# Combine-and-first-layernorm stage: the residual x and the output bias move from the tensor engine to row-layout adds on the vector and Pool engines

A Trainium2 kernel in raw Bass, reviewed for correctness before it was run.

## The reference

~~~python
import numpy as np
import jax
import jax.numpy as jnp
def _softmax(x, axis=-1):
    return jax.nn.softmax(x, axis=axis)
def _gelu(x):
    return jax.nn.gelu(x, approximate=True)
def _silu(x):
    return jax.nn.silu(x)
def _sigmoid(x):
    return jax.nn.sigmoid(x)
def _layernorm(x, axis=-1, eps=1e-05):
    m = jnp.mean(x, axis=axis, keepdims=True)
    v = jnp.var(x, axis=axis, keepdims=True)
    return (x - m) / jnp.sqrt(v + eps)
def _scatter_add(tgt, idx, src, axis=0):
    return tgt.at[idx].add(src)
def _segment_sum(src, seg, n):
    return jax.ops.segment_sum(src, seg, n)
kernel_name = 'mk_gnn_resnorm_d2_gnn_r8_0943e0'
def setup_inputs(seed: int=0):
    np.random.seed(seed)
    _w = jnp.asarray
    def _rec_inputs():
        import jax
        import jax.numpy as jnp
        _gk = jax.random.key(seed)
        x = -0.000202 + 1 * jax.random.normal(jax.random.fold_in(_gk, 1), (12500, 64), jnp.float32)
        src = jax.random.randint(jax.random.fold_in(_gk, 2), (200000,), 0, 12500, jnp.int32)
        dst = jax.random.randint(jax.random.fold_in(_gk, 3), (200000,), 0, 12500, jnp.int32)
        _o = jnp.argsort(dst, stable=True)
        src = src[_o]
        dst = dst[_o]
        edge_attr_32 = 0.000155561 + 1.00019 * jax.random.normal(jax.random.fold_in(_gk, 12), (200000, 32), jnp.float32)
        return (x, src, dst, edge_attr_32)
    x, src, dst, edge_attr_32 = _rec_inputs()
    def _L0_gnn_setup():
        import jax, jax.numpy as jnp
        import numpy as np
        N_NODES = 12500
        N_EDGES = 150000
        N_FEAT = 64
        N_EDGE_FEAT = 32
        HIDDENS = 128
        N_TARGETS = 64
        def _glorot(key, fan_in, fan_out):
            lim = 1.0 / np.sqrt(fan_in)
            return jax.random.uniform(key, (fan_in, fan_out), jnp.float32, -lim, lim)
        def _mlp(h, W1, b1, W2, b2):
            h = jax.nn.leaky_relu(h @ W1 + b1, negative_slope=0.01)
            return h @ W2 + b2
        key = jax.random.key(seed)
        ks = jax.random.split(key, 20)
        inp = {'x': jax.random.normal(ks[0], (N_NODES, N_FEAT), jnp.float32), 'edge_index': jax.random.randint(ks[1], (2, N_EDGES), 0, N_NODES, jnp.int32), 'edge_attr': jax.random.normal(ks[2], (N_EDGES, N_EDGE_FEAT), jnp.float32), 'u': jax.random.normal(ks[3], (1,), jnp.float32), 'batch': jnp.zeros((N_NODES,), jnp.int32)}
        din = N_FEAT + N_EDGE_FEAT
        inp['W1f'] = _glorot(ks[4], din, HIDDENS)
        inp['b1f'] = jnp.zeros((HIDDENS,), jnp.float32)
        inp['W2f'] = _glorot(ks[5], HIDDENS, N_TARGETS)
        inp['b2f'] = jnp.zeros((N_TARGETS,), jnp.float32)
        inp['W1p'] = _glorot(ks[6], din, HIDDENS)
        inp['b1p'] = jnp.zeros((HIDDENS,), jnp.float32)
        inp['W2p'] = _glorot(ks[7], HIDDENS, N_TARGETS)
        inp['b2p'] = jnp.zeros((N_TARGETS,), jnp.float32)
        inp['Wc1'] = _glorot(ks[8], 2 * N_TARGETS, HIDDENS)
        inp['bc1'] = jnp.zeros((HIDDENS,), jnp.float32)
        inp['Wc2'] = _glorot(ks[9], HIDDENS, N_TARGETS)
        inp['bc2'] = jnp.zeros((N_TARGETS,), jnp.float32)
        return inp
    _L0_gnn_all = _L0_gnn_setup()
    _L0_gnn_in = {k: v for k, v in _L0_gnn_all.items() if k in ('u', 'W1f', 'b1f', 'W2f', 'b2f', 'W1p', 'b1p', 'W2p', 'b2p', 'Wc1', 'bc1', 'Wc2', 'bc2')}
    del _L0_gnn_all
    def _L1_gnn_setup():
        import jax, jax.numpy as jnp
        import numpy as np
        N_NODES = 12500
        N_EDGES = 200000
        IN_DIM = 64
        HID = 64
        EPS = 1e-12
        def _sage_layer(x, src, dst, deg_inv, Wl, bl, Wr):
            n = x.shape[0]
            agg = jax.ops.segment_sum(x[src], dst, num_segments=n) * deg_inv
            h = agg @ Wl.T + bl + x @ Wr.T
            norm = jnp.maximum(jnp.linalg.norm(h, axis=-1, keepdims=True), EPS)
            return jax.nn.relu(h / norm)
        key = jax.random.key(seed)
        ks = jax.random.split(key, 8)
        x = jax.random.normal(ks[0], (N_NODES, IN_DIM), dtype=jnp.float32)
        edge_index = jax.random.randint(ks[1], (2, N_EDGES), 0, N_NODES, dtype=jnp.int64)
        s = 1.0 / np.sqrt(IN_DIM)
        Wl0 = jax.random.uniform(ks[2], (HID, IN_DIM), jnp.float32, -s, s)
        bl0 = jnp.zeros((HID,), jnp.float32)
        Wr0 = jax.random.uniform(ks[3], (HID, IN_DIM), jnp.float32, -s, s)
        sh = 1.0 / np.sqrt(HID)
        Wl1 = jax.random.uniform(ks[4], (HID, HID), jnp.float32, -sh, sh)
        bl1 = jnp.zeros((HID,), jnp.float32)
        Wr1 = jax.random.uniform(ks[5], (HID, HID), jnp.float32, -sh, sh)
        return {'x': x, 'edge_index': edge_index, 'Wl0': Wl0, 'bl0': bl0, 'Wr0': Wr0, 'Wl1': Wl1, 'bl1': bl1, 'Wr1': Wr1}
    _L1_gnn_all = _L1_gnn_setup()
    _L1_gnn_in = {k: v for k, v in _L1_gnn_all.items() if k in ('Wl0', 'bl0', 'Wr0', 'Wl1', 'bl1', 'Wr1')}
    del _L1_gnn_all
    return {'x': x, 'src': src, 'dst': dst, 'edge_attr_32': edge_attr_32, 'L0_gnn_u': _L0_gnn_in['u'], 'L0_gnn_W1f': _L0_gnn_in['W1f'], 'L0_gnn_b1f': _L0_gnn_in['b1f'], 'L0_gnn_W2f': _L0_gnn_in['W2f'], 'L0_gnn_b2f': _L0_gnn_in['b2f'], 'L0_gnn_W1p': _L0_gnn_in['W1p'], 'L0_gnn_b1p': _L0_gnn_in['b1p'], 'L0_gnn_W2p': _L0_gnn_in['W2p'], 'L0_gnn_b2p': _L0_gnn_in['b2p'], 'L0_gnn_Wc1': _L0_gnn_in['Wc1'], 'L0_gnn_bc1': _L0_gnn_in['bc1'], 'L0_gnn_Wc2': _L0_gnn_in['Wc2'], 'L0_gnn_bc2': _L0_gnn_in['bc2'], 'L1_gnn_Wl0': _L1_gnn_in['Wl0'], 'L1_gnn_bl0': _L1_gnn_in['bl0'], 'L1_gnn_Wr0': _L1_gnn_in['Wr0'], 'L1_gnn_Wl1': _L1_gnn_in['Wl1'], 'L1_gnn_bl1': _L1_gnn_in['bl1'], 'L1_gnn_Wr1': _L1_gnn_in['Wr1']}
def reference(x, src, dst, edge_attr_32, L0_gnn_u, L0_gnn_W1f, L0_gnn_b1f, L0_gnn_W2f, L0_gnn_b2f, L0_gnn_W1p, L0_gnn_b1p, L0_gnn_W2p, L0_gnn_b2p, L0_gnn_Wc1, L0_gnn_bc1, L0_gnn_Wc2, L0_gnn_bc2, L1_gnn_Wl0, L1_gnn_bl0, L1_gnn_Wr0, L1_gnn_Wl1, L1_gnn_bl1, L1_gnn_Wr1):
    import jax
    import jax.numpy as jnp
    def _L0_gnn_ref(x, edge_index, edge_attr, u, batch, W1f, b1f, W2f, b2f, W1p, b1p, W2p, b2p, Wc1, bc1, Wc2, bc2):
        import jax, jax.numpy as jnp
        import numpy as np
        N_NODES = 12500
        N_EDGES = 150000
        N_FEAT = 64
        N_EDGE_FEAT = 32
        HIDDENS = 128
        N_TARGETS = 64
        def _glorot(key, fan_in, fan_out):
            lim = 1.0 / np.sqrt(fan_in)
            return jax.random.uniform(key, (fan_in, fan_out), jnp.float32, -lim, lim)
        def _mlp(h, W1, b1, W2, b2):
            h = jax.nn.leaky_relu(h @ W1 + b1, negative_slope=0.01)
            return h @ W2 + b2
        n_nodes = x.shape[0]
        n1, n2 = (edge_index[0], edge_index[1])
        future_in = jnp.concatenate([x[n2], edge_attr], axis=1)
        future_out = _mlp(future_in, W1f, b1f, W2f, b2f)
        future_agg = jax.ops.segment_sum(future_out, n1, num_segments=n_nodes)
        past_in = jnp.concatenate([x[n1], edge_attr], axis=1)
        past_out = _mlp(past_in, W1p, b1p, W2p, b2p)
        past_sum = jax.ops.segment_sum(past_out, n2, num_segments=n_nodes)
        counts = jax.ops.segment_sum(jnp.ones((past_out.shape[0],), x.dtype), n2, num_segments=n_nodes)
        past_agg = past_sum / jnp.maximum(counts, 1.0)[:, None]
        flow = jnp.concatenate([past_agg, future_agg], axis=1)
        out = _mlp(flow, Wc1, bc1, Wc2, bc2)
        return out + x
    def _L1_gnn_ref(x, edge_index, Wl0, bl0, Wr0, Wl1, bl1, Wr1):
        import jax, jax.numpy as jnp
        import numpy as np
        N_NODES = 12500
        N_EDGES = 200000
        IN_DIM = 64
        HID = 64
        EPS = 1e-12
        def _sage_layer(x, src, dst, deg_inv, Wl, bl, Wr):
            n = x.shape[0]
            agg = jax.ops.segment_sum(x[src], dst, num_segments=n) * deg_inv
            h = agg @ Wl.T + bl + x @ Wr.T
            norm = jnp.maximum(jnp.linalg.norm(h, axis=-1, keepdims=True), EPS)
            return jax.nn.relu(h / norm)
        src, dst = (edge_index[0], edge_index[1])
        deg = jax.ops.segment_sum(jnp.ones((src.shape[0],), x.dtype), dst, num_segments=x.shape[0])
        deg_inv = (1.0 / jnp.maximum(deg, 1.0))[:, None]
        h = _sage_layer(x, src, dst, deg_inv, Wl0, bl0, Wr0)
        h = _sage_layer(h, src, dst, deg_inv, Wl1, bl1, Wr1)
        return h
    edge_index = jnp.stack([src, dst])
    batch0 = jnp.zeros((12500,), jnp.int32)
    x = _layernorm(x + _L0_gnn_ref(x, edge_index, edge_attr_32, L0_gnn_u, batch0, L0_gnn_W1f, L0_gnn_b1f, L0_gnn_W2f, L0_gnn_b2f, L0_gnn_W1p, L0_gnn_b1p, L0_gnn_W2p, L0_gnn_b2p, L0_gnn_Wc1, L0_gnn_bc1, L0_gnn_Wc2, L0_gnn_bc2), axis=-1)
    x = _layernorm(x + _L1_gnn_ref(x, edge_index, L1_gnn_Wl0, L1_gnn_bl0, L1_gnn_Wr0, L1_gnn_Wl1, L1_gnn_bl1, L1_gnn_Wr1), axis=-1)
    return x
_drawn_inputs = setup_inputs
def setup_inputs(seed=0):
    import zlib
    import numpy as np
    out = dict(_drawn_inputs(seed))
    spreads = {'L0_gnn_b1f': (0.0, 0.1),
     'L0_gnn_b2f': (0.0, 0.1),
     'L0_gnn_b1p': (0.0, 0.8),
     'L0_gnn_b2p': (0.0, 0.8),
     'L0_gnn_bc1': (0.0, 0.358),
     'L0_gnn_bc2': (0.0, 0.1),
     'L1_gnn_bl0': (0.0, 0.8),
     'L1_gnn_bl1': (0.0, 0.1)}
    factors = {'L0_gnn_W1p': 8.0, 'L0_gnn_W2p': 3.815, 'L1_gnn_Wl0': 4.344}
    for name, (base, spread) in spreads.items():
        noise = np.random.default_rng([zlib.crc32(name.encode()), seed]).standard_normal(out[name].shape)
        drawn = base * np.exp(spread * noise) if base else spread * noise
        out[name] = jnp.asarray(drawn.astype(out[name].dtype))
    for name, factor in factors.items():
        out[name] = (out[name] * factor).astype(out[name].dtype)
    return out
~~~

## The kernel before

This version passed the check below.

Parts that the change does not touch are left out, as marked.

~~~python
from contextlib import ExitStack
import concourse.bass as bass
from concourse import mybir
F32 = mybir.dt.float32
I32 = mybir.dt.int32
F16 = mybir.dt.float16
BF16 = mybir.dt.bfloat16
ALU = mybir.AluOpType
ACT = mybir.ActivationFunctionType
AX_X = mybir.AxisListType.X
P = 128
N = 12500
E = 200000
D = 64
DE = 32
H = 128
TILES = 4
GROUP = TILES * P
GROUPS = -(-E // GROUP)
LAST = E - GROUP
OVERLAP = (GROUPS - 1) * GROUP - LAST
PAIRS = (GROUPS - 1) // 2
W = 64
NW = N + W
BLOCKS = -(-N // P)
NP = BLOCKS * P
SBG = 15
SBS = 16
PEG = SBG * SBS
SPAN = 512
NA = N + SPAN
POOLG = 10
AHEAD = 4
INDEXED = 40
TABLE = PEG + SBS * POOLG
RANKED = PEG // 2
XB = 7
XPCS = 3
RING = 7
AR = 2
LEAD = 8
DR = 14
PW = XPCS * 64
STEPS = SBS * BLOCKS
CHUNKED = STEPS // RING
MID = 4
CH = 500
CP, CQ = 125, 4
CHUNKS = N // CH
NB = 3
ROWS = 12800
PARTS = 4
ZCOLS = ROWS * D // P // PARTS
ZREP = 4
XPARTS = 5
XC = CHUNKS // XPARTS
HALF = NW // 2
XFIRST = 6
LOADS = [98, 98, 98, GROUPS - 3 * 98]
EPS_LN = 1e-5
EPS_NORM = 1e-12
SLOPE = 0.01
def build(nc, x, src, dst, ea, W1f, b1f, W2f, b2f, W1p, b1p, W2p, b2p, Wc1, bc1, Wc2, bc2,
          Wl0, bl0, Wr0, Wl1, bl1, Wr1, out):
    future = [nc.dram_tensor(f"future{q}", [ROWS, D], F32).ap() for q in range(TILES)]
    xT = nc.dram_tensor("xT", [D, NW], F32).ap()
    x1 = nc.dram_tensor("x1", [N + P, D], F32).ap()
    h1 = nc.dram_tensor("h1", [N + P, D], F32).ap()
    invT = nc.dram_tensor("invT", [D, N], F32).ap()
    blkrow = nc.dram_tensor("blkrow", [PEG, GROUP], F16).ap()
    lanes = nc.dram_tensor("lanes", [SBS, BLOCKS, P], F16).ap()
    ctx = ExitStack()
    with ctx:
        def sb(name, shape, dt=F32):
            return ctx.enter_context(nc.sbuf_tensor(name, shape, dt))
        stage = [ExitStack()]
        def tmp(name, shape, dt=F32):
            return stage[0].enter_context(nc.sbuf_tensor(name, shape, dt))
        stage_sems = []
        def tsem(name):
            stage_sems.append(stage[0].enter_context(nc.semaphore(name)))
# ... lines 82 to 92 left out
        def ps(name, shape):
            return ctx.enter_context(nc.psum_tensor(name, shape, F32))
        def sem(name):
            return ctx.enter_context(nc.semaphore(name))
# ... lines 97 to 116 left out
        w2f = sb("w2f", [H, D])
        w2p = sb("w2p", [H, D])
        b2frow = sb("b2frow", [P, D])
        b2pcol = sb("b2pcol", [D, 1])
        wc1 = sb("wc1", [2 * D, H])
        bc1col = sb("bc1col", [H, 1])
        wc2 = sb("wc2", [H, D])
        bc2col = sb("bc2col", [D, 1])
        wc2c = sb("wc2c", [H, D])
        xc = sb("xc", [D + 1, D])
        wlr = sb("wlr", [D, 2, 2 * D])
        wlrT = sb("wlrT", [2 * D, 2, D])
        blrow = sb("blrow", [CP, 2, D])
        inv = sb("inv", [CP, CHUNKS, CQ])
        src_i = sb("src_i", [P, TABLE + POOLG, TILES], I32)
        rel = sb("rel", [P, TABLE, TILES])
        base0 = sb("base0", [1, TABLE])
        base = sb("base", [1, TABLE])
        base_i = sb("base_i", [1, TABLE], I32)
# ... lines 136 to 155 left out
        WEIGHTS = [
# ... lines 157 to 162 left out
        ]
        def natural(t):
            return t.rearrange("k (p q) -> k q p", q=CQ)
        def slots(t):
# ... lines 167 to 207 left out
        with nc.Block() as block:
            @block.sync
            def _(sp):
# ... lines 211 to 220 left out
                for i in range(XPARTS):
                    own = slice(i * XC * CH, (i + 1) * XC * CH)
                    sp.wait_ge(sA_T, (i + 1) * XC)
                    sp.dma_start(xT[:, own], xT_all[:, own]).then_inc(sA_xT[i], 16)
            @block.gpsimd
            def _(pool):
# ... lines 227 to 245 left out
                def clear_table(q):
                    part = future[q].rearrange("(h p r) d -> h p (r d)", h=PARTS, p=P)
                    for h in range(PARTS):
                        pool.dma_start(part[h].rearrange("p (k n) -> p k n", k=ZREP),
                                       zero[:, :].unsqueeze(1).to_broadcast([P, ZREP, ZCOLS // ZREP])).then_inc(sA_zeroed, 16)
                pool.wait_ge(sA_zero, 1)
                pool.dma_start(xT[:, N:NW], zero[0:D, 0:W]).then_inc(sA_pad, 16)
                pool.wait_ge(s_iota, 6)
                for t in (x1, h1):
# ... lines 255 to 265 left out
                for i in range(XPARTS):
                    pool.wait_ge(sA_xT[i], 16)
                    pool.memset(cnt[:, i * XC * CH:(i + 1) * XC * CH], 0.0).then_inc(s_clear, 1)
                pool.memset(cnt[:, N:NW], 0.0).then_inc(s_clear, 1)
                pool.wait_ge(sA_pad, 48)
            @block.scalar
            def _(act):
# ... lines 273 to 281 left out
                for c in range(CHUNKS):
                    act.wait_ge(sA_t, c + 1)
                    act.copy(natural(xT_all[:, c * CH:(c + 1) * CH]), slots(bank[c % 2][0:D, 0:CH])).then_inc(sA_T, 1)
            @block.tensor
            def _(pe):
# ... lines 287 to 319 left out
                pe.wait_ge(s_off, 1)
                pe.matmul(bank[4][:, 0:PEG], triu[0:1, :], off[:, :], start=True, stop=True).then_inc(s_offb, 1)
                pe.wait_ge(s_weights, 16 * len(WEIGHTS))
                for k in range(4):
                    pe.transpose(bank[6][0:D, k * D:(k + 1) * D], wlr[:, k // 2, (k % 2) * D:(k % 2 + 1) * D],
                                 ident[0:D, 0:D])
                pe.transpose(bank[6][0:D, 2 * H:3 * H], wc2[:, :], ident[:, :]).then_inc(s_wt, 1)
                pe.wait_ge(s_wtc, 1)
                pe.wait_ge(s_centre, 1)
                pe.matmul(bank[7][:, 0:D], wc2T[:, :], centre[:, :], start=True, stop=True)
                pe.matmul(bank[7][0:1, D:2 * D], bc2col[:, :], centre[:, :], start=True, stop=True).then_inc(s_wc, 1)
            @block.vector
            def _(dve):
                dve.memset(w1pe[0:W, :], 0.0).then_inc(s_pad, 1)
                dve.wait_ge(s_idx[0], 16 * 5)
                for p0, p1, c0, c1 in parts:
                    dve.tensor_copy(dst_f[p0:p1, c0:c1, :], dst_g[p0:p1, c0:c1, :]).then_inc(s_float, 1)
                dve.wait_ge(s_float, 2)
                for p0, p1, c0, c1 in parts:
                    dve.tensor_reduce(low[p0:p1, c0:c1], dst_f[p0:p1, c0:c1, :], AX_X, ALU.min).then_inc(s_ext, 1)
                    dve.tensor_reduce(high[p0:p1, c0:c1], dst_f[p0:p1, c0:c1, :], AX_X, ALU.max).then_inc(s_ext, 1)
                dve.wait_ge(s_ext, 4)
                for c in range(4):
                    dve.tensor_scalar(dst_f[0:LOADS[c], c, :], dst_f[0:LOADS[c], c, :], low[0:LOADS[c], c:c + 1],
                                      None, ALU.subtract).then_inc(s_rel, 1)
                for p0, p1, c0, c1 in parts:
                    dve.tensor_tensor(span[p0:p1, c0:c1], high[p0:p1, c0:c1], low[p0:p1, c0:c1],
                                      ALU.subtract).then_inc(s_rel, 1)
                dve.wait_ge(s_idx[1], 16 * 5)
                dve.tensor_single_scalar(blk_i[:, :, :], src_g[:, 0:3, :], 7, ALU.logical_shift_right).then_inc(s_blki, 1)
                dve.wait_ge(s_blki, 1)
                dve.tensor_copy(blk16[:, :, :], blk_i[:, :, :]).then_inc(s_blk16, 1)
                for p0, p1, c0, c1 in parts:
                    dve.tensor_copy(src_f[p0:p1, c0:c1, :], src_g[p0:p1, c0:c1, :]).then_inc(s_float, 1)
                dve.wait_ge(s_float, 4)
                dve.wait_ge(s_const, 7)
                dve.tensor_tensor(centre[:, :], ident[0:D, 0:D], mean[:, :], ALU.subtract).then_inc(s_centre, 1)
                dve.wait_ge(s_centre, 1)
                dve.tensor_scalar(xc[0:D, :], centre[:, :], 2.0, None, ALU.mult)
                k = 0
                g0 = 0
                for c, size in enumerate(LOADS):
                    for to in (rel, src_i):
                        dve.wait_ge(s_turn, k + 1)
                        t = bank[2 + k % 2][:, 0:TILES * size].rearrange("p (q g) -> p q g", q=TILES)
                        dve.tensor_copy(to[:, g0:g0 + size, :].rearrange("p g q -> p q g"), t).then_inc(s_turned, 1)
                        k += 1
                    g0 += size
# ... lines 368 to 380 left out
                dve.memset(base0[:, GROUPS:TABLE], 0.0)
                dve.tensor_copy(base0[:, 0:GROUPS], bank[4][0:1, 0:GROUPS]).then_inc(s_turned, 1)
                dve.tensor_copy(spans[:, :], bank[5][0:1, 0:GROUPS]).then_inc(s_row, 1)
                dve.wait_ge(s_row, 1)
                dve.tensor_reduce(widest[:, :], spans[:, :], AX_X, ALU.max).then_inc(s_row, 1)
                dve.wait_ge(s_row, 2)
                dve.tensor_copy(widest_i[:, :], widest[:, :]).then_inc(s_row, 1)
# ... lines 388 to 394 left out
                dve.tensor_tensor(off[:, :].rearrange("a (s g) -> a s g", s=SBS), first,
                                  first[:, :, 0:1].to_broadcast([1, SBS, SBG]), ALU.subtract).then_inc(s_off, 1)
                dve.tensor_single_scalar(part_i[:, :, :], src_i[:, 0:PEG, :], 7, ALU.logical_shift_right).then_inc(s_key, 1)
                dve.tensor_single_scalar(part_k[:, :, :], src_i[:, 0:PEG, :], P - 1, ALU.bitwise_and).then_inc(s_key, 1)
# ... lines 399 to 403 left out
                dve.wait_ge(s_key, 4)
                dve.tensor_scalar(bad[:, :, :], drel[:, :, :], float(SPAN), 200.0, ALU.is_ge, ALU.mult).then_inc(s_key, 1)
                dve.tensor_scalar(keys[:, :, 2, :], drel[:, :, :], 1.0, 600.0, ALU.add, ALU.min)
                dve.wait_ge(s_key, 5)
                dve.scalar_tensor_tensor(out=keys[:, :, 0, :], in0=bad[:, :, :], scalar=1.0, in1=part_i[:, :, :],
                                         op0=ALU.add, op1=ALU.add)
                dve.wait_ge(s_wt, 1)
                dve.tensor_copy(wc2T[:, :], bank[6][0:D, 2 * H:3 * H]).then_inc(s_wtc, 1)
                turned = bank[6][0:D, 0:4 * D].rearrange("p (l a d) -> p l a d", l=2, a=2)
                dve.tensor_copy(wlrT[0:D, :, :], turned[:, :, 0, :])
                dve.tensor_copy(wlrT[D:2 * D, :, :], turned[:, :, 1, :])
                dve.wait_ge(s_wc, 1)
                dve.tensor_copy(wc2c[:, :], bank[7][:, 0:D])
                dve.tensor_copy(xc[D:D + 1, :], bank[7][0:1, D:2 * D])
                dve.wait_ge(sA_t, CHUNKS)
                dve.memset(acc[:, HALF:NA], 0.0)
        next_stage()
        rounds = nc.values_load(rounds_i[0:1, 0:1], min_val=1, max_val=N // W + 1)
        srcm = tmp("srcm", [P, GROUPS, TILES])
        comb = tmp("comb", [P, 2, TILES, W + DE])
        xwin = tmp("xwin", [D, 2, W])
        wwin = tmp("wwin", [W + DE + 1, 2, H])
        gbuf = tmp("gbuf", [P, 2, TILES, D])
# ... lines 427 to 454 left out
        def esem(name):
            edge_sems.append(stage[0].enter_context(nc.semaphore(name)))
# ... lines 457 to 533 left out
        with nc.Fori(0, rounds) as r:
            with nc.Block() as block:
                @block.sync
                def _(sp):
# ... lines 538 to 541 left out
                    def step(g, pair, b, early, ranked):
                        if ranked(0):
                            if not early:
                                sp.wait_ge(s_member, g - 1)
                            row_g = blkrow[g:g + 1, :] if isinstance(g, int) else blkrow[bass.DynSlice(g, 1), :]
                            sp.dma_start(blkb[:, b, :], row_g.to_broadcast([BLOCKS, GROUP])).then_inc(s_blk[b], 16)
                        if not early:
                            sp.wait_ge(s_T, g - 1)
# ... lines 550 to 554 left out
                        sp.sem_inc(s_sp_open, 1)
                        sp.dma_start(xwin[:, b, :], xT[:, bass.DynSlice(at, W)]).then_inc(s_win[b], 16)
                    over_groups(sp, step)
                @block.gpsimd
# ... lines 559 to 596 left out
                def _(dve):
                    for b in range(2):
                        dve.tensor_copy(gidx[:, b, :], src_i[:, b, :]).then_inc(s_gidx, 1)
                    windows(dve, s_prep)
                    dve.tensor_scalar(inwin, rel[:, 0:GROUPS, :], window[:, 0:1], None, ALU.subtract).then_inc(s_prep, 1)
                    dve.memset(meta[:, :, :, :], 0.0).then_inc(s_meta, 1)
                    dve.memset(carry[:, :], 0.0)
# ... lines 604 to 606 left out
                    dve.scalar_tensor_tensor(out=inwin, in0=inwin, scalar=float(W), in1=srcm[:, :, :],
                                             op0=ALU.is_lt, op1=ALU.mult).then_inc(s_prep, 1)
                    dve.wait_ge(s_prep, 4)
                    dve.tensor_scalar(srcm[:, :, :], src_i[:, 0:GROUPS, :], dump[:, 0:1], None, ALU.subtract).then_inc(s_prep, 1)
# ... lines 611 to 667 left out
                    def places(k):
# ... lines 669 to 682 left out
                        for q in range(TILES):
                            for c in range(2):
                                dve.tensor_scalar(value[:, q, c, :], iota16[:, 0:BLOCKS], keyf[:, 0, q:q + 1],
                                                  keyf[:, c + 1, q:q + 1], ALU.is_equal, ALU.mult).then_inc(s_place, 1)
                    meta_v = meta[:, :, :, :].rearrange("p s c b -> p (s c b)")
                    def keep_places(k):
# ... lines 689 to 728 left out
                def _(act):
                    def summed(g, b):
                        if not (isinstance(g, int) and g < 2):
                            act.wait_ge(s_scdone, g)
                        act.wait_ge(s_D, g + 1)
                        act.copy(sbuf[:, b, :, :], psD[:, 0:TILES * D].rearrange("p (q d) -> p q d", q=TILES)).then_inc(s_sb, 1)
                    def step(g, pair, b, early, ranked):
                        if not early:
                            act.wait_ge(s_P, g - 1)
                        act.wait_ge(s_T, g + 1)
                        act.copy(featT[0:W + DE, b, :], psT[0:W + DE, :]).then_inc(s_stk, 1)
                        act.wait_ge(s_W, g + 1)
                        act.copy(wwin[0:W, b, :], psW).then_inc(s_wwin, 1)
                        act.wait_ge(s_X, g + 1)
                        act.copy(srcT[0:D, b, :], psX[0:D, :]).then_inc(s_srcT, 1)
                        if not (isinstance(g, int) and g == 0):
                            summed(g - 1, 1 - b)
# ... lines 746 to 756 left out
                def _(pe):
# ... lines 758 to 806 left out
                    def step(g, pair, b, early, ranked):
# ... lines 808 to 829 left out
                        pe.sem_inc(s_pe_open, 1)
                        pe.matmul(psW, xwin[:, b, :], w1fx[:, :], start=True, stop=True).then_inc(s_W, 1)
                        pe.wait_ge(s_gat[b], r * gathered[b] + (64 * pair + 64))
                        if not first:
# ... lines 834 to 844 left out
                        pe.wait_ge(s_stk, g + 1)
                        pe.matmul(psF[:, :], wwin[:, b, :], featT[:, b, :], start=True, stop=True).then_inc(s_F, 1)
                        if not first:
                            pe.wait_ge(s_hp, g)
# ... lines 849 to 859 left out
        next_stage()
        def stages(*works):
            for t in range(CHUNKS + len(works) - 1):
                for s in reversed(range(len(works))):
                    if works[s] and 0 <= t - s < CHUNKS:
                        works[s](t - s)
        def buffers(where, *shapes):
            return [tmp(f"{where}_{name}", [rows, NB, n]) for name, rows, n in shapes]
        x1_c = x1[0:N, :].rearrange("(c p q) d -> c p (q d)", p=CP, q=CQ)
        h1_c = h1[0:N, :].rearrange("(c p q) d -> c p (q d)", p=CP, q=CQ)
        out_c = out.rearrange("(c p q) d -> c p (q d)", p=CP, q=CQ)
        future_c = [f[0:N, :].rearrange("(c p q) d -> c p (q d)", p=CP, q=CQ) for f in future]
        def chunk(t, c):
            return t[:, c * CH:(c + 1) * CH]
        def stored(sems, c, each=1):
            return sems[c % NB], 16 * each * (c // NB)
        def all_stored(eng, sems, each=1):
            for b in range(NB):
                eng.wait_ge(sems[b], 16 * each * len(range(b, CHUNKS, NB)))
        def by_slot(t):
            return t.rearrange("p (q d) -> p q d", q=CQ)
        def per_node(t):
            return t.unsqueeze(2).to_broadcast([CP, CQ, D])
        fut = tmp("fut", [CP, NB, TILES, CQ * D])
        fsum, past, flow, hidc, xT_b, yc, sq, var, rows, spread_b = buffers(
            "c", ("fsum", CP, CQ * D), ("past", D, CH), ("flow", 2 * D, CH), ("hidc", H, CH), ("xTb", D + 1, CH),
            ("yc", CP, CQ * D), ("sq", CP, CQ * D), ("var", CP, CQ), ("rows", CP, CQ * D), ("spread", D, CH))
        ranked = tmp("ranked", [P, PEG, TILES])
        most = tmp("most", [P, 1])
        mostrow = tmp("mostrow", [1, 4])
        lane16 = tmp("lane16", [BLOCKS, SBS, P], F16)
        (c_left, c_mostT) = [tsem(f"c_left{i}") for i in range(2)]
        (c_turned, c_lane, c_lane_st) = [tsem(f"c_lane{i}") for i in range(3)]
        (c_ones, c_s1, c_s2, c_sum, c_P, c_C, c_past, c_max, c_inv, c_I, c_flow, c_F, c_fT, c_H, c_hb, c_hc, c_O, c_yc,
         c_sq, c_var, c_sd, c_rs, c_rows, c_T, c_x1T, c_spread) = [tsem(f"c_{i}") for i in range(26)]
        c_fut = [tsem(f"c_fut{b}") for b in range(NB)]
        c_xT = [tsem(f"c_xT{b}") for b in range(NB)]
        c_st = [tsem(f"c_st{b}") for b in range(NB)]
        c_inv_st = [tsem(f"c_inv_st{b}") for b in range(NB)]
        psP, psFu, psH, psO, psTr, psC = bank[0:6]
        psI = bank[6:8]
        with nc.Block() as block:
            @block.sync
            def _(sp):
                def load_futures(c):
                    if c >= NB:
                        sp.wait_ge(c_sum, c - NB + 1)
                    for k in range(TILES):
                        sp.dma_start(fut[:, c % NB, k, :], future_c[k][c]).then_inc(c_fut[c % NB], 16)
                def load_x(c):
                    if c >= NB:
                        sp.wait_ge(c_O, c - NB + 1)
                    sp.dma_start(xT_b[0:D, c % NB, :], xT[:, c * CH:(c + 1) * CH]).then_inc(c_xT[c % NB], 16)
                def store_rows(c):
                    sp.wait_ge(c_rows, c + 1)
                    sp.dma_start(x1_c[c], rows[:, c % NB, :]).then_inc(c_st[c % NB], 16)
                def store_inverse(c):
                    sp.wait_ge(c_spread, c + 1)
                    sp.dma_start(chunk(invT, c), spread_b[:, c % NB, :]).then_inc(c_inv_st[c % NB], 16)
                stages(load_futures, None, load_x, None, store_inverse, None, None, store_rows)
                all_stored(sp, c_st)
                all_stored(sp, c_inv_st)
            @block.gpsimd
            def _(pool):
                def sum_tables(c):
                    b = c % NB
                    pool.wait_ge(c_fut[b], 16 * TILES * (c // NB + 1))
                    if c >= NB:
                        pool.wait_ge(c_F, c - NB + 1)
                    pool.tensor_tensor(fsum[:, b, :], fut[:, b, 0, :], fut[:, b, 1, :], ALU.add).then_inc(c_s1, 1)
                    pool.wait_ge(c_s1, c + 1)
                    pool.tensor_tensor(fsum[:, b, :], fsum[:, b, :], fut[:, b, 2, :], ALU.add).then_inc(c_s2, 1)
                    pool.wait_ge(c_s2, c + 1)
                    pool.tensor_tensor(fsum[:, b, :], fsum[:, b, :], fut[:, b, 3, :], ALU.add).then_inc(c_sum, 1)
                def clear_sums(c):
                    pool.wait_ge(c_P, c + 1)
                    pool.memset(chunk(acc[0:D, :], c), 0.0)
                pool.memset(acc[0:D, N:NA], 0.0)
                stages(None, sum_tables, None, clear_sums)
            @block.vector
            def _(dve):
                dve.memset(xT_b[D:D + 1, :, :], 1.0).then_inc(c_ones, 1)
                dve.tensor_single_scalar(ranked[:, :, :], rank16[:, :, :], float(P), ALU.is_le).then_inc(c_left, 1)
                dve.wait_ge(c_left, 1)
                dve.scalar_tensor_tensor(out=ranked[:, :, :], in0=keys[:, :, 0, :], scalar=float(P), in1=ranked[:, :, :],
                                         op0=ALU.is_le, op1=ALU.mult).then_inc(c_left, 1)
                dve.tensor_scalar(rel[:, 0:PEG, :], rel[:, 0:PEG, :], float(W), None, ALU.add).then_inc(c_left, 1)
                dve.wait_ge(c_left, 3)
                dve.scalar_tensor_tensor(out=rel[:, 0:PEG, :], in0=ranked[:, :, :], scalar=-1.0e6, in1=rel[:, 0:PEG, :],
                                         op0=ALU.mult, op1=ALU.add).then_inc(c_left, 1)
                dve.wait_ge(c_left, 4)
                dve.tensor_reduce(most[:, :], rel[:, :, :].rearrange("p g q -> p (g q)"), AX_X, ALU.max).then_inc(c_left, 1)
                def leftover():
                    dve.wait_ge(c_mostT, 1)
                    dve.tensor_reduce(mostrow[:, 0:1], psO[0:1, 0:P], AX_X, ALU.max).then_inc(c_left, 1)
                    dve.wait_ge(c_left, 6)
                    dve.tensor_single_scalar(mostrow[:, 1:2], mostrow[:, 0:1], float(W), ALU.is_ge).then_inc(c_left, 1)
                    dve.tensor_scalar(mostrow[:, 2:3], rounds_i[:, :], -1.0, None, ALU.add).then_inc(c_left, 1)
                    dve.wait_ge(c_left, 8)
                    dve.tensor_tensor(mostrow[:, 3:4], mostrow[:, 1:2], mostrow[:, 2:3], ALU.mult).then_inc(c_left, 1)
                    dve.wait_ge(c_left, 9)
                    dve.tensor_scalar(passes_i[:, :], mostrow[:, 3:4], 1.0, None, ALU.add)
                    dve.tensor_scalar(length_i[:, :], mostrow[:, 1:2], float(GROUPS - 1), 1.0, ALU.mult, ALU.add)
                def past_side(c):
                    b = c % NB
                    if c >= NB:
                        dve.wait_ge(c_flow, c - NB + 1)
                    dve.wait_ge(c_P, c + 1)
                    dve.scalar_tensor_tensor(out=past[:, b, :], in0=chunk(cnt, c), scalar=b2pcol[:, 0:1],
                                             in1=psP[0:D, 0:CH], op0=ALU.mult, op1=ALU.add).then_inc(c_past, 1)
                    dve.wait_ge(c_C, c + 1)
                    dve.tensor_scalar(inv[:, c, :], psC[0:CP, 0:CQ], 1.0, None, ALU.max).then_inc(c_max, 1)
                    dve.wait_ge(c_max, c + 1)
                    dve.reciprocal(inv[:, c, :], inv[:, c, :]).then_inc(c_inv, 1)
                def past_mean(c):
                    b = c % NB
                    if c >= NB:
                        dve.wait_ge(c_H, c - NB + 1)
                    dve.wait_ge(c_past, c + 1)
                    dve.wait_ge(c_I, c + 1)
                    dve.tensor_tensor(natural(flow[0:D, b, :]), natural(past[:, b, :]), slots(psI[c % 2][0:D, 0:CH]),
                                      ALU.mult).then_inc(c_flow, 1)
                def leaky(c):
                    b = c % NB
                    dve.wait_ge(c_hb, c + 1)
                    dve.scalar_tensor_tensor(out=hidc[:, b, :], in0=hidc[:, b, :], scalar=SLOPE, in1=hidc[:, b, :],
                                             op0=ALU.mult, op1=ALU.max).then_inc(c_hc, 1)
                def variance(c):
                    b = c % NB
                    if c >= NB:
                        dve.wait_ge(c_rs, c - NB + 1)
                    dve.wait_ge(c_sq, c + 1)
                    dve.tensor_reduce(var[:, b, :], by_slot(sq[:, b, :]), AX_X, ALU.add).then_inc(c_var, 1)
                def normal(c):
                    b = c % NB
                    dve.wait_ge(c_sd, c + 1)
                    dve.reciprocal(var[:, b, :], var[:, b, :]).then_inc(c_rs, 1)
                    if c >= NB:
                        dve.wait_ge(*stored(c_st, c))
                        dve.wait_ge(c_T, c - NB + 1)
                    dve.wait_ge(c_rs, c + 1)
                    dve.tensor_tensor(by_slot(rows[:, b, :]), by_slot(yc[:, b, :]), per_node(var[:, b, :]),
                                      ALU.mult).then_inc(c_rows, 1)
                stages(None, past_side, past_mean, leaky, None, variance, normal)
                leftover()
            @block.scalar
            def _(act):
                act.wait_ge(c_turned, 1)
                for k in range(4):
                    n = min(4, SBS - 4 * k)
                    act.copy(lane16[:, 4 * k:4 * k + n, :],
                             bank[1 + k][0:BLOCKS, 0:n * P].rearrange("b (s p) -> b s p", s=n)).then_inc(c_lane, 1)
                act.wait_ge(c_lane, 4)
                act.dma_start(lanes.rearrange("s b p -> b s p"), lane16[:, :, :]).then_inc(c_lane_st, 16)
                def future_side(c):
                    if c >= NB:
                        act.wait_ge(c_H, c - NB + 1)
                    act.wait_ge(c_F, c + 1)
                    act.copy(natural(flow[D:2 * D, c % NB, :]), slots(psFu[0:D, 0:CH])).then_inc(c_fT, 1)
                def hidden(c):
                    if c >= NB:
                        act.wait_ge(c_O, c - NB + 1)
                    act.wait_ge(c_H, c + 1)
                    act.activation(hidc[:, c % NB, :], psH[:, 0:CH], ACT.Identity, bias=bc1col[:, 0:1]).then_inc(c_hb, 1)
                def centred(c):
                    b = c % NB
                    if c >= NB:
                        act.wait_ge(c_rows, c - NB + 1)
                        act.wait_ge(c_var, c - NB + 1)
                    act.wait_ge(c_O, c + 1)
                    act.activation(sq[:, b, :], psO[0:CP, 0:CQ * D], ACT.Square).then_inc(c_sq, 1)
                    act.copy(yc[:, b, :], psO[0:CP, 0:CQ * D]).then_inc(c_yc, 1)
                def deviation(c):
                    b = c % NB
                    act.wait_ge(c_var, c + 1)
                    act.activation(var[:, b, :], var[:, b, :], ACT.Sqrt, bias=eps[0:CP, 0:1], scale=1.0 / D).then_inc(c_sd, 1)
                def turned(c):
                    act.wait_ge(c_T, c + 1)
                    act.copy(natural(chunk(acc[D:2 * D, :], c)), slots(psTr[0:D, 0:CH])).then_inc(c_x1T, 1)
                def keep_inverse(c):
                    act.wait_ge(c_past, c + 1)
                    act.wait_ge(c_C, c + 1)
                    act.wait_ge(c_I, c + 1)
                    act.wait_ge(c_flow, c + 1)
                    if c >= NB:
                        act.wait_ge(*stored(c_inv_st, c))
                    act.copy(natural(spread_b[:, c % NB, :]), slots(psI[c % 2][0:D, 0:CH])).then_inc(c_spread, 1)
                def spread(c):
                    hidden(c)
                    keep_inverse(c)
                stages(None, None, future_side, spread, centred, deviation, None, turned)
                act.wait_ge(c_lane_st, 16)
            @block.tensor
            def _(pe):
                for i in range(SBS):
                    last = pe.matmul(bank[1 + i // 4][0:BLOCKS, (i % 4) * P:(i % 4 + 1) * P], meta[:, i, 0, :],
                                     ident16[:, :], start=True, stop=True)
                last.then_inc(c_turned, 1)
                pe.wait_ge(c_ones, 1)
                pe.wait_ge(c_lane, 4)
                def past_side(c):
                    if c >= 1:
                        pe.wait_ge(c_past, c)
                    pe.matmul(psP[0:D, 0:CH], w2p[:, :], chunk(acc, c), start=True, stop=True).then_inc(c_P, 1)
                    if c >= 1:
                        pe.wait_ge(c_max, c)
                    v = natural(chunk(cnt[0:1, :], c))
                    for q in range(CQ):
                        last = pe.transpose(psC[0:CP, q:q + 1], v[:, q, :], ident[0:1, 0:1])
                    last.then_inc(c_C, 1)
                def spread_inverse(c):
                    pe.wait_ge(c_inv, c + 1)
                    if c >= 2:
                        pe.wait_ge(c_spread, c - 1)
                    for q in range(CQ):
                        last = pe.transpose(psI[c % 2][0:D, q * CP:(q + 1) * CP], inv[:, c, q:q + 1].to_broadcast([CP, D]),
                                            ident[0:CP, 0:CP])
                    last.then_inc(c_I, 1)
                    pe.wait_ge(c_sum, c + 1)
                    if c >= 1:
                        pe.wait_ge(c_fT, c)
                    for q in range(CQ):
                        last = pe.transpose(psFu[0:D, q * CP:(q + 1) * CP], fsum[:, c % NB, q * D:(q + 1) * D],
                                            ident[0:CP, 0:CP])
                    last.then_inc(c_F, 1)
                def hidden(c):
                    pe.wait_ge(c_flow, c + 1)
                    pe.wait_ge(c_fT, c + 1)
                    if c >= 1:
                        pe.wait_ge(c_hb, c)
                    pe.matmul(psH[:, 0:CH], wc1[:, :], flow[:, c % NB, :], start=True, stop=True).then_inc(c_H, 1)
                def centred(c):
                    b = c % NB
                    pe.wait_ge(c_xT[b], 16 * (c // NB + 1))
                    pe.wait_ge(c_hc, c + 1)
                    if c >= 1:
                        pe.wait_ge(c_yc, c)
                    for q in range(CQ):
                        o = psO[0:CP, q * D:(q + 1) * D]
                        pe.matmul(o, natural(hidc[:, b, :])[:, q, :], wc2c[:, :], start=True, stop=False)
                        last = pe.matmul(o, natural(xT_b[:, b, :])[:, q, :], xc[:, :], start=False, stop=True)
                    last.then_inc(c_O, 1)
                def turn_back(c):
                    pe.wait_ge(c_rows, c + 1)
                    if c >= 1:
                        pe.wait_ge(c_x1T, c)
                    for q in range(CQ):
                        last = pe.transpose(psTr[0:D, q * CP:(q + 1) * CP], rows[:, c % NB, q * D:(q + 1) * D],
                                            ident[0:CP, 0:CP])
                    last.then_inc(c_T, 1)
                stages(None, past_side, spread_inverse, hidden, centred, None, None, turn_back)
                pe.wait_ge(c_left, 5)
                pe.wait_ge(c_yc, CHUNKS)
                pe.transpose(psO[0:1, 0:P], most[:, 0:1], ident[:, :]).then_inc(c_mostT, 1)
        next_stage()
        passes = nc.values_load(passes_i[0:1, 0:1], min_val=1, max_val=N // W + 1)
        length = nc.values_load(length_i[0:1, 0:1], min_val=1, max_val=GROUPS)
        ONE_SLOT = [0, 1, 2, 3] * 2 + [0, 1]
        SUM_SLOT = [0, 1] * 5
        TAKE = [49 * m // 5 + 10 for m in range(POOLG)]
        ADDED = [at + 2 for at in TAKE]
# ... lines 1121 to 1127 left out
        ADDS = POOLG + 3
        for layer in range(2):
# ... lines 1130 to 1140 left out
            L = f"L{layer}_"
# ... lines 1142 to 1176 left out
            with nc.Block() as block:
# ... lines 1178 to 1205 left out
                def _(dve):
# ... lines 1207 to 1216 left out
                    for c in range(BLOCKS // XB):
                        own_b = slice(c * XB, (c + 1) * XB)
                        dve.wait_ge(t_hi, c + 1)
                        dve.tensor_tensor(xf[:, c % 3, :, :], xf[:, c % 3, :, :], pieces[:, own_b, 0:D],
                                          ALU.subtract).then_inc(t_rest, 1)
                        dve.wait_ge(t_mid, c + 1)
                        dve.tensor_tensor(pieces[:, own_b, 2 * D:3 * D], xf[:, c % 3, :, :], pieces[:, own_b, D:2 * D],
                                          ALU.subtract).then_inc(t_x, 1)
                    def sources(k):
                        dve.wait_ge(t_ln[k % 3], 16 * (k // 3 + 1))
# ... lines 1227 to 1576 left out
_INS = ['x', 'src', 'dst', 'edge_attr_32', 'L0_gnn_W1f', 'L0_gnn_b1f', 'L0_gnn_W2f', 'L0_gnn_b2f',
        'L0_gnn_W1p', 'L0_gnn_b1p', 'L0_gnn_W2p', 'L0_gnn_b2p', 'L0_gnn_Wc1', 'L0_gnn_bc1', 'L0_gnn_Wc2', 'L0_gnn_bc2',
        'L1_gnn_Wl0', 'L1_gnn_bl0', 'L1_gnn_Wr0', 'L1_gnn_Wl1', 'L1_gnn_bl1', 'L1_gnn_Wr1']
_OUTS = [((N, D), 'float32')]
def kernel(**inputs):
# ... lines 1582 to 1587 left out
    for name in _INS:
        a = _np.ascontiguousarray(inputs[name])
        arrays[f"in_{name}_dram"] = a
        args.append(nc.dram_tensor(f"in_{name}_dram", a.shape, _mybir.dt.from_np(a.dtype), kind="ExternalInput").ap())
    for i, (shape, dtype) in enumerate(_OUTS):
        dt = _mybir.dt.from_np(_np.dtype(dtype))
        args.append(nc.dram_tensor(f"out_{i}_dram", shape, dt, kind="ExternalOutput").ap())
# ... lines 1595 to 1598 left out
~~~

## The change

The combine stage formed the centred pre-norm rows entirely on the tensor engine, with a second accumulating matmul of transposed x plus a ones row against `xc`. The new version loads x in row layout, computes 2x − 2·mean(x) on the vector engine, adds a centred bias row `bcrow` on Pool, and adds the result to the single remaining matmul while it leaves PSUM. This halves the matmuls of that step and removes the two ScalarE reads of the PSUM bank. `bcrow` is prepared once in the first stage by a matmul with a broadcast bias column.

~~~diff
--- before.py
+++ after.py
@@ -122,9 +122,9 @@
         bc1col = sb("bc1col", [H, 1])
         wc2 = sb("wc2", [H, D])
         bc2col = sb("bc2col", [D, 1])
         wc2c = sb("wc2c", [H, D])
-        xc = sb("xc", [D + 1, D])
+        bcrow = sb("bcrow", [CP, D])
         wlr = sb("wlr", [D, 2, 2 * D])
         wlrT = sb("wlrT", [2 * D, 2, D])
         blrow = sb("blrow", [CP, 2, D])
         inv = sb("inv", [CP, CHUNKS, CQ])
@@ -326,9 +326,9 @@
                 pe.transpose(bank[6][0:D, 2 * H:3 * H], wc2[:, :], ident[:, :]).then_inc(s_wt, 1)
                 pe.wait_ge(s_wtc, 1)
                 pe.wait_ge(s_centre, 1)
                 pe.matmul(bank[7][:, 0:D], wc2T[:, :], centre[:, :], start=True, stop=True)
-                pe.matmul(bank[7][0:1, D:2 * D], bc2col[:, :], centre[:, :], start=True, stop=True).then_inc(s_wc, 1)
+                pe.matmul(bank[7][0:CP, D:2 * D], bc2col[:, :].to_broadcast([D, CP]), centre[:, :], start=True, stop=True).then_inc(s_wc, 1)
             @block.vector
             def _(dve):
                 dve.memset(w1pe[0:W, :], 0.0).then_inc(s_pad, 1)
                 dve.wait_ge(s_idx[0], 16 * 5)
@@ -354,9 +354,8 @@
                 dve.wait_ge(s_float, 4)
                 dve.wait_ge(s_const, 7)
                 dve.tensor_tensor(centre[:, :], ident[0:D, 0:D], mean[:, :], ALU.subtract).then_inc(s_centre, 1)
                 dve.wait_ge(s_centre, 1)
-                dve.tensor_scalar(xc[0:D, :], centre[:, :], 2.0, None, ALU.mult)
                 k = 0
                 g0 = 0
                 for c, size in enumerate(LOADS):
                     for to in (rel, src_i):
@@ -413,9 +412,9 @@
                 dve.tensor_copy(wlrT[0:D, :, :], turned[:, :, 0, :])
                 dve.tensor_copy(wlrT[D:2 * D, :, :], turned[:, :, 1, :])
                 dve.wait_ge(s_wc, 1)
                 dve.tensor_copy(wc2c[:, :], bank[7][:, 0:D])
-                dve.tensor_copy(xc[D:D + 1, :], bank[7][0:1, D:2 * D])
+                dve.tensor_copy(bcrow[:, :], bank[7][0:CP, D:2 * D])
                 dve.wait_ge(sA_t, CHUNKS)
                 dve.memset(acc[:, HALF:NA], 0.0)
         next_stage()
         rounds = nc.values_load(rounds_i[0:1, 0:1], min_val=1, max_val=N // W + 1)
@@ -867,8 +866,9 @@
             return [tmp(f"{where}_{name}", [rows, NB, n]) for name, rows, n in shapes]
         x1_c = x1[0:N, :].rearrange("(c p q) d -> c p (q d)", p=CP, q=CQ)
         h1_c = h1[0:N, :].rearrange("(c p q) d -> c p (q d)", p=CP, q=CQ)
         out_c = out.rearrange("(c p q) d -> c p (q d)", p=CP, q=CQ)
+        x_c = x.rearrange("(c p q) d -> c p (q d)", p=CP, q=CQ)
         future_c = [f[0:N, :].rearrange("(c p q) d -> c p (q d)", p=CP, q=CQ) for f in future]
         def chunk(t, c):
             return t[:, c * CH:(c + 1) * CH]
         def stored(sems, c, each=1):
@@ -880,21 +880,23 @@
             return t.rearrange("p (q d) -> p q d", q=CQ)
         def per_node(t):
             return t.unsqueeze(2).to_broadcast([CP, CQ, D])
         fut = tmp("fut", [CP, NB, TILES, CQ * D])
-        fsum, past, flow, hidc, xT_b, yc, sq, var, rows, spread_b = buffers(
-            "c", ("fsum", CP, CQ * D), ("past", D, CH), ("flow", 2 * D, CH), ("hidc", H, CH), ("xTb", D + 1, CH),
+        fsum, past, flow, hidc, xn, xm, xsum, yc, sq, var, rows, spread_b = buffers(
+            "c", ("fsum", CP, CQ * D), ("past", D, CH), ("flow", 2 * D, CH), ("hidc", H, CH), ("xn", CP, CQ * D),
+            ("xm", CP, CQ * D), ("xsum", CP, CQ),
             ("yc", CP, CQ * D), ("sq", CP, CQ * D), ("var", CP, CQ), ("rows", CP, CQ * D), ("spread", D, CH))
         ranked = tmp("ranked", [P, PEG, TILES])
         most = tmp("most", [P, 1])
         mostrow = tmp("mostrow", [1, 4])
         lane16 = tmp("lane16", [BLOCKS, SBS, P], F16)
         (c_left, c_mostT) = [tsem(f"c_left{i}") for i in range(2)]
         (c_turned, c_lane, c_lane_st) = [tsem(f"c_lane{i}") for i in range(3)]
-        (c_ones, c_s1, c_s2, c_sum, c_P, c_C, c_past, c_max, c_inv, c_I, c_flow, c_F, c_fT, c_H, c_hb, c_hc, c_O, c_yc,
-         c_sq, c_var, c_sd, c_rs, c_rows, c_T, c_x1T, c_spread) = [tsem(f"c_{i}") for i in range(26)]
+        (c_s1, c_s2, c_sum, c_P, c_C, c_past, c_max, c_inv, c_I, c_flow, c_F, c_fT, c_H, c_hb, c_hc, c_O, c_yc,
+         c_sq, c_var, c_sd, c_rs, c_rows, c_T, c_x1T, c_spread) = [tsem(f"c_{i}") for i in range(25)]
         c_fut = [tsem(f"c_fut{b}") for b in range(NB)]
-        c_xT = [tsem(f"c_xT{b}") for b in range(NB)]
+        (c_xsum, c_xmean, c_xm, c_xb) = [tsem(f"c_x{i}") for i in range(4)]
+        c_xn = [tsem(f"c_xn{b}") for b in range(NB)]
         c_st = [tsem(f"c_st{b}") for b in range(NB)]
         c_inv_st = [tsem(f"c_inv_st{b}") for b in range(NB)]
         psP, psFu, psH, psO, psTr, psC = bank[0:6]
         psI = bank[6:8]
@@ -907,10 +909,10 @@
                     for k in range(TILES):
                         sp.dma_start(fut[:, c % NB, k, :], future_c[k][c]).then_inc(c_fut[c % NB], 16)
                 def load_x(c):
                     if c >= NB:
-                        sp.wait_ge(c_O, c - NB + 1)
-                    sp.dma_start(xT_b[0:D, c % NB, :], xT[:, c * CH:(c + 1) * CH]).then_inc(c_xT[c % NB], 16)
+                        sp.wait_ge(c_xm, c - NB + 1)
+                    sp.dma_start(xn[:, c % NB, :], x_c[c]).then_inc(c_xn[c % NB], 16)
                 def store_rows(c):
                     sp.wait_ge(c_rows, c + 1)
                     sp.dma_start(x1_c[c], rows[:, c % NB, :]).then_inc(c_st[c % NB], 16)
                 def store_inverse(c):
@@ -933,13 +935,16 @@
                     pool.tensor_tensor(fsum[:, b, :], fsum[:, b, :], fut[:, b, 3, :], ALU.add).then_inc(c_sum, 1)
                 def clear_sums(c):
                     pool.wait_ge(c_P, c + 1)
                     pool.memset(chunk(acc[0:D, :], c), 0.0)
+                def add_bias(c):
+                    v = by_slot(xm[:, c % NB, :])
+                    pool.wait_ge(c_xm, c + 1)
+                    pool.tensor_tensor(v, v, bcrow[:, :].unsqueeze(1).to_broadcast([CP, CQ, D]), ALU.add).then_inc(c_xb, 1)
                 pool.memset(acc[0:D, N:NA], 0.0)
-                stages(None, sum_tables, None, clear_sums)
+                stages(None, sum_tables, None, clear_sums, add_bias)
             @block.vector
             def _(dve):
-                dve.memset(xT_b[D:D + 1, :, :], 1.0).then_inc(c_ones, 1)
                 dve.tensor_single_scalar(ranked[:, :, :], rank16[:, :, :], float(P), ALU.is_le).then_inc(c_left, 1)
                 dve.wait_ge(c_left, 1)
                 dve.scalar_tensor_tensor(out=ranked[:, :, :], in0=keys[:, :, 0, :], scalar=float(P), in1=ranked[:, :, :],
                                          op0=ALU.is_le, op1=ALU.mult).then_inc(c_left, 1)
@@ -978,13 +983,35 @@
                     dve.wait_ge(c_past, c + 1)
                     dve.wait_ge(c_I, c + 1)
                     dve.tensor_tensor(natural(flow[0:D, b, :]), natural(past[:, b, :]), slots(psI[c % 2][0:D, 0:CH]),
                                       ALU.mult).then_inc(c_flow, 1)
+                def centre_x(c):
+                    b = c % NB
+                    if c >= NB:
+                        dve.wait_ge(c_yc, c - NB + 1)
+                    dve.wait_ge(c_xn[b], 16 * (c // NB + 1))
+                    dve.tensor_reduce(xsum[:, b, :], by_slot(xn[:, b, :]), AX_X, ALU.add).then_inc(c_xsum, 1)
+                    dve.wait_ge(c_xsum, c + 1)
+                    dve.tensor_scalar(xsum[:, b, :], xsum[:, b, :], 2.0 / D, None, ALU.mult).then_inc(c_xmean, 1)
+                    dve.wait_ge(c_xmean, c + 1)
+                    dve.scalar_tensor_tensor(out=by_slot(xm[:, b, :]), in0=by_slot(xn[:, b, :]), scalar=2.0,
+                                             in1=per_node(xsum[:, b, :]), op0=ALU.mult, op1=ALU.subtract).then_inc(c_xm, 1)
+                def centred(c):
+                    b = c % NB
+                    if c >= NB:
+                        dve.wait_ge(c_rows, c - NB + 1)
+                        dve.wait_ge(c_sq, c - NB + 1)
+                    dve.wait_ge(c_xb, c + 1)
+                    dve.wait_ge(c_O, c + 1)
+                    dve.tensor_tensor(yc[:, b, :], psO[0:CP, 0:CQ * D], xm[:, b, :], ALU.add).then_inc(c_yc, 1)
                 def leaky(c):
                     b = c % NB
                     dve.wait_ge(c_hb, c + 1)
                     dve.scalar_tensor_tensor(out=hidc[:, b, :], in0=hidc[:, b, :], scalar=SLOPE, in1=hidc[:, b, :],
                                              op0=ALU.mult, op1=ALU.max).then_inc(c_hc, 1)
+                def both(c):
+                    leaky(c)
+                    centre_x(c)
                 def variance(c):
                     b = c % NB
                     if c >= NB:
                         dve.wait_ge(c_rs, c - NB + 1)
@@ -999,9 +1026,9 @@
                         dve.wait_ge(c_T, c - NB + 1)
                     dve.wait_ge(c_rs, c + 1)
                     dve.tensor_tensor(by_slot(rows[:, b, :]), by_slot(yc[:, b, :]), per_node(var[:, b, :]),
                                       ALU.mult).then_inc(c_rows, 1)
-                stages(None, past_side, past_mean, leaky, None, variance, normal)
+                stages(None, past_side, past_mean, both, centred, variance, normal)
                 leftover()
             @block.scalar
             def _(act):
                 act.wait_ge(c_turned, 1)
@@ -1023,13 +1050,11 @@
                     act.activation(hidc[:, c % NB, :], psH[:, 0:CH], ACT.Identity, bias=bc1col[:, 0:1]).then_inc(c_hb, 1)
                 def centred(c):
                     b = c % NB
                     if c >= NB:
-                        act.wait_ge(c_rows, c - NB + 1)
                         act.wait_ge(c_var, c - NB + 1)
-                    act.wait_ge(c_O, c + 1)
-                    act.activation(sq[:, b, :], psO[0:CP, 0:CQ * D], ACT.Square).then_inc(c_sq, 1)
-                    act.copy(yc[:, b, :], psO[0:CP, 0:CQ * D]).then_inc(c_yc, 1)
+                    act.wait_ge(c_yc, c + 1)
+                    act.activation(sq[:, b, :], yc[:, b, :], ACT.Square).then_inc(c_sq, 1)
                 def deviation(c):
                     b = c % NB
                     act.wait_ge(c_var, c + 1)
                     act.activation(var[:, b, :], var[:, b, :], ACT.Sqrt, bias=eps[0:CP, 0:1], scale=1.0 / D).then_inc(c_sd, 1)
@@ -1054,9 +1079,8 @@
                 for i in range(SBS):
                     last = pe.matmul(bank[1 + i // 4][0:BLOCKS, (i % 4) * P:(i % 4 + 1) * P], meta[:, i, 0, :],
                                      ident16[:, :], start=True, stop=True)
                 last.then_inc(c_turned, 1)
-                pe.wait_ge(c_ones, 1)
                 pe.wait_ge(c_lane, 4)
                 def past_side(c):
                     if c >= 1:
                         pe.wait_ge(c_past, c)
@@ -1089,16 +1113,14 @@
                         pe.wait_ge(c_hb, c)
                     pe.matmul(psH[:, 0:CH], wc1[:, :], flow[:, c % NB, :], start=True, stop=True).then_inc(c_H, 1)
                 def centred(c):
                     b = c % NB
-                    pe.wait_ge(c_xT[b], 16 * (c // NB + 1))
                     pe.wait_ge(c_hc, c + 1)
                     if c >= 1:
                         pe.wait_ge(c_yc, c)
                     for q in range(CQ):
                         o = psO[0:CP, q * D:(q + 1) * D]
-                        pe.matmul(o, natural(hidc[:, b, :])[:, q, :], wc2c[:, :], start=True, stop=False)
-                        last = pe.matmul(o, natural(xT_b[:, b, :])[:, q, :], xc[:, :], start=False, stop=True)
+                        last = pe.matmul(o, natural(hidc[:, b, :])[:, q, :], wc2c[:, :], start=True, stop=True)
                     last.then_inc(c_O, 1)
                 def turn_back(c):
                     pe.wait_ge(c_rows, c + 1)
                     if c >= 1:
~~~

## The check

The check is the build for the chip, then a run in the instruction-level simulator with its race detector on. The run must end, and the outputs must be finite and agree with the reference within bounds. The ways it can end:

A. it passes
B. a data race: two accesses to the same memory (SBUF, PSUM or DRAM) that nothing orders, a PSUM bank conflict among them
C. a semaphore race: a wait that different increments can meet, or an increment or clear that is not ordered with a wait and can change what the wait sees
D. deadlock or hang: instructions wait on each other for ever, whether the build finds the cycle, the simulator stops, or the run times out
E. NaN or inf turns up in an output or on the way
F. wrong values: finite, but they differ from the reference by more than the check allows
G. a read of memory that was never written or still holds another tile's data, or an access out of bounds
H. the build refuses the kernel: no space, an operand or instruction that the hardware rules do not allow, or a check of the builder such as low-precision accumulation
I. the chip stops the program with an error

## The review, before the run

**Algebra and layout.** The old `psO` held hid·wc2c + x·2(I − mean) + centred bc2. The new `yc` is `psO + xm`. `xm` is `2.0*xn - xsum`, with `xsum` scaled by `2.0 / D` (twice the row mean), plus `bcrow`, so the result is the same. `x_c` uses "(c p q) d -> c p (q d)", as `x1_c` does. It matches `natural(hidc)[:, q, :]`, where a chunk's node is p·4+q. 25·125·4 = 12500.

**`bcrow`.** `bc2col[:, :].to_broadcast([D, CP])` as the stationary operand gives a 125×64 output whose rows are all bc2ᵀ·centre. A zero-step stationary operand already exists in `inv[:, c, q:q+1].to_broadcast([CP, D])`. The second `start=True` in `bank[7]` clears bits, not data, and nothing accumulates there afterwards. The copy waits on `s_wc`, which the last matmul raises.

**`xn`.** SP writes it and DVE reads it under `c_xn[b]` at 16·(c//3+1). Reuse waits for `c_xm >= c-2`, raised by the last reader of chunk c−3. Only one load per semaphore is outstanding.

**`xsum`.** Reduce, scale and use are separated by `c_xsum` and `c_xmean`. Reuse three chunks later follows `c_yc`, which follows `c_xb` and so `c_xm`.

**`xm`.** DVE writes it, Pool adds in place after `c_xm >= c+1`, and DVE reads after `c_xb >= c+1`. The rewrite waits for `c_yc >= c-2`, so chunk c−3 has been read.

**`yc`.** The writer is now DVE. The readers are ACT Square (`c_sq >= c-2`) and DVE `normal` (`c_rows >= c-2`), and `centred` waits for both. `normal` reads `yc` behind the chain `c_yc`, `c_sq`, `c_var`, `c_sd`.

**`sq`.** ACT keeps its `c_var` wait, and its dropped `c_rows` wait protected only `yc`.

**`psO`.** PE writes, and DVE is now the only reader per chunk. PE waits `c_yc >= c` before the next chunk. The final transpose of `most` waits `c_yc >= 25`. DVE takes one PSUM input, which is legal. The opening lane matmuls in banks 1–4 are still closed by `c_lane`, 4. Dropping `c_ones` is safe because the ones row is gone.

**Deadlock, by trip T.**
- PE waits only on work from trip T−1 or earlier: `c_hc` for T−4, `c_yc` for T−5, `c_flow` for T−3, `c_sum` for T−2.
- Pool `add_bias(T-4)` waits on `centre_x(T-4)`, which is DVE trip T−1. It therefore delays `sum_tables(T-1)` without closing a loop.
- SP `load_x(T-2)` needs `centre_x(T-5)`, which is DVE trip T−2.
- Inside one trip the DVE/ACT order is variance, deviation; DVE centred, ACT centred; ACT hidden, DVE leaky. Program order on both engines agrees with it.
- All new stages run for 25 chunks, and `leftover` starts after the last `c_rows`, so PE can reach `c_mostT`.

**Shapes and names.** `buffers` returns twelve tensors for twelve names. 25 semaphores are unpacked from `range(25)`. The `c_x0..3` and `c_xn0..2` names are new and made by `tsem`. The broadcasts are 3-D. All SBUF pairs in the new DVE instructions start at partition 0.

**Space.** `xTb` took 6000 bytes per partition. `xn`, `xm` and `xsum` take 3072 + 3072 + 48 = 6192, so the stage grows by 192 bytes. `bcrow` equals `xc` at 256. Semaphores grow by three. The persistent allocations are partly out of view, so the slack cannot be computed exactly.

**Numerics.** Everything is fp32, and an explicit mean replaces the matmul form of it. The variance input is still centred.

**Least trusted place.** The in-place hand-over of `xm` from DVE to Pool and back carries the most new ordering; every edge there has a wait. The remaining doubt is the unseen SBUF and semaphore budget, and any use of `bank[7]` columns 64–127 in omitted first-stage lines.

Chances: A 91%, B 2%, C 1%, D 1%, E 0.5%, F 1%, G 0.5%, H 2.5%, I 0.5%.

Forecast: A

## The result

The version passed the check. It also gave the right result on a Trainium2 chip.

## Why

The run shows that the build, the race detector and the values are all in order, and the chip agreed. No run with a part left out is shown, so the slips below are read from the code and were not run.

**`xn`, from SP to DVE.** The old transposed x was consumed by PE, so `load_x` waited on `c_O`. The new buffer is consumed by `centre_x`, and the wait moved with it: `sp.wait_ge(c_xm, c - NB + 1)`. `c_xm` is raised by the last instruction that reads `xn`. The old `c_O` wait by itself would not have covered that read. PE's `centred` needs only `c_hc` from the DVE stage `both`, and `leaky` raises that before `centre_x` runs. `c_O` could then rise while `xn` was still being read.

**`xm`, from DVE to Pool and back.** DVE writes it and raises `c_xm`. Pool adds in place after `pool.wait_ge(c_xm, c + 1)` and raises `c_xb`. DVE reads it after `dve.wait_ge(c_xb, c + 1)`. Without either wait, two engines would touch the same bytes unordered. The rewrite three chunks later waits for `c_yc`, raised by the instruction that read the old contents.

**`psO`.** PE overwrites it after `pe.wait_ge(c_yc, c)`. Before, `c_yc` was raised by the second of two in-order ACT reads. Now it is raised by the one DVE `tensor_tensor`. By itself this covers every read of the chunk in `psO`, because Square was moved to read `yc[:, b, :]`. A Square still reading `psO` would not have been covered by the DVE's `c_yc`. The closing transpose of `most` waits for `c_yc` at `CHUNKS`, so the bank is free by then.

**Stage order.** `both` is DVE stage 3, and `centred` is stage 4 on DVE, PE and ACT; `add_bias` is Pool stage 4. In trip T, Pool's `add_bias(T-4)` needs `c_xm` from DVE trip T−1. DVE's `centred(T-4)` needs that Pool add and PE's matmul of trip T, which itself needs `c_hc` from DVE trip T−1. No wait here depends on an instruction that stands behind it on the same engine. Had `centre_x` stood behind `centred` of the same chunk on DVE, the earlier `c_xb` wait would have depended on a later DVE instruction, and the stage would have stopped.

**`bcrow`.** The matmul with `bc2col[:, :].to_broadcast([D, CP])` makes 125 equal rows, and the copy waits on `s_wc`. The copy raises no semaphore for Pool. It is written in the first stage's block and read in a later one, the same pattern as `wc2c`, which PE reads. A one-row result would have broken the Pool add, since each partition needs its own copy.

**Values.** The projection 2x·(I − mean) became `2.0*xn` minus twice the row mean, with `2.0 / D` as the factor. Using `1.0 / D` would have left the rows uncentred, and the following stage takes the sum of squares as variance without subtracting a mean. Both x and x1 use the same "(c p q) d -> c p (q d)" view, so rows meet their own nodes.

**Not settled.** How much SBUF and how many semaphores remain is not shown; the build only proves that the new total fits. Some of the new DVE waits repeat what program order on that engine already suggests: `variance` of the next-older chunk has already waited for a later `c_sq` than `centred` asks for. Whether the detector would have asked for those waits is not shown.

## On a chip

The Trainium skill's PSUM page describes a collision error when two engines touch one bank and quadrant at once, reads included. The check counts a PSUM bank conflict among the data races, and the version passed it. The code orders each chunk's hand-over of `psO` between PE and DVE by `c_O` and `c_yc`, and that of the closing transpose by `c_yc` and `c_mostT`. The version also gave the right result on a Trainium2 chip. How many chip runs were made is not shown.

## The review in hindsight

The forecast of A was right. The deciding step was following each buffer to its new last reader: "Reuse waits for `c_xm >= c-2`, raised by the last reader of chunk c−3" for `xn`, and "DVE is now the only reader per chunk" for `psO`. The trip numbers in the deadlock part also hold when counted again from the stage lists.

There are two small gaps. For `bcrow` the review stops at "The copy waits on `s_wc`" and does not say what orders that copy before Pool's read. The copy itself raises no semaphore; it appears to be ordered by the boundary between blocks, as for `wc2c`. The deadlock part also leaves out the new edge inside a trip, in which DVE `centred` waits for Pool's `add_bias` of the same trip. It closes no loop, because `add_bias` comes first in its Pool trip and its one wait is for DVE trip T−1. Neither gap changes the verdict.

## What to carry to other kernels

When a step moves to another engine, find for each buffer the new last reader on each engine and check that the reuse waits rest on semaphores raised by those readers, or by work ordered after them; a wait kept from the old path may now rise too early. When a PSUM evacuation changes engines, make sure every other read of the bank has moved as well or is ordered by a wait of its own, because the producer's wait does not cover another engine's read that nothing orders before the raising instruction. In a software pipeline, write down the trip of each waiter and each raiser, and check that no wait stands ahead of an instruction on its own engine on which its raiser depends, directly or through another engine.
